# A change to a kernel

A Trainium2 kernel in raw Bass. Each change is traced through the code before it is run; then its result is given, and at the end why.

## The inputs

From the reference program:

~~~python
kernel_name = 'mk_gps_d1_gnn_r8_4f7cbd'
~~~

The reference program's inputs, by name, type and shape:

~~~text
x: float32 [6250, 256]
src: int32 [100000]
dst: int32 [100000]
edge_type_16: int32 [100000]
edge_weight1: float32 [100000, 1]
L0_gnn_weight: float32 [16, 256, 256]
L0_mix_Wqkv: float32 [256, 768]
L0_mix_Wproj: float32 [256, 256]
L0_mix_bproj: float32 [256]
L0_mix_ln_g: float32 [256]
L0_mix_ln_b: float32 [256]
L0_mix_Wg1: float32 [256, 64]
L0_mix_bg1: float32 [64]
L0_mix_Wg2: float32 [64, 256]
L0_mix_bg2: float32 [256]
L0_ffn_router_w: float32 [8, 256]
L0_ffn_w1: float32 [8, 256, 256]
L0_ffn_b1: float32 [8, 256]
L0_ffn_w2: float32 [8, 256, 256]
L0_ffn_b2: float32 [8, 256]
~~~

## The kernel

This version passes the check below. Parts that the changes do not touch are left out, as marked.

~~~python
from contextlib import ExitStack
import concourse.bass as bass
from concourse import mybir
ALU = mybir.AluOpType
ACT = mybir.ActivationFunctionType
AX = mybir.AxisListType
F32 = mybir.dt.float32
F32R = mybir.dt.float32r
I32 = mybir.dt.int32
U32 = mybir.dt.uint32
P = 128
EPS = 1e-5
HI, LO = 0, 1
PASSES = ((HI, HI), (LO, HI), (HI, LO))
class Tally:
    def __init__(self, sem):
        self.sem, self.n = sem, 0
    def inc(self, instruction):
        instruction.then_inc(self.sem, 1)
        self.n = self.n + 1
    def link(self, eng, instruction):
        self.inc(instruction)
        eng.wait_ge(self.sem, self.n)
def gps_layer(nc, x, src, dst, rel, norm, Wr, Wqkv, Wproj, bproj, ln_g, ln_b, Wg1, bg1, Wg2, bg2,
              router_w, w1, b1, w2, b2, out):
    N, C = x.shape
    E = src.shape[0]
    R = Wr.shape[0]
    X = router_w.shape[0]
    G = Wg1.shape[1]
    NT = -(-N // P)
    TAIL = N - (NT - 1) * P
    NP = NT // 2
    CC = C // P
    HEAD = C // 8
    NB = P // HEAD
    EPT = 16
    SUP = 4
    WIN = P
    STEP = 64
    SHIFT = 4
    TAIL_GROUPS = EPT // SUP + 1
    ER = 99
    EB = 8
    ET = ER * EB
    PAD_DST = -100000
    VW = P + 1
    KVW = C + CC * VW
    WC = 4
    AHEAD = 2 * X
    FAR = 1 << 19
    SLOTS = 7
    RING = 16
    assert N * EPT == E and NT == 2 * NP + 1 and NT % SLOTS == 0 and CC == 2
    assert -(-E // P) + SHIFT <= (8 * NP + TAIL_GROUPS) * SUP <= ET and 4 * EB * P == RING * C
    table = nc.dram_tensor("table", [NT * P * R, C], F32).ap()
    kv_d = nc.dram_tensor("kv_d", [NT, P, KVW], F32).ap()
    xt_d = nc.dram_tensor("xt_d", [NT, P, 2 * C], F32).ap()
    hg_d = nc.dram_tensor("hg_d", [NT, G, P], F32).ap()
    dsl_d = nc.dram_tensor("dsl_d", [P, ET], F32).ap()
    gnn_d = nc.dram_tensor("gnn_d", [NT * P, C], F32).ap()
    ctx = ExitStack()
    with ctx:
        def sb(name, shape, dt, where=ctx):
            return where.enter_context(nc.sbuf_tensor(name, shape, dt))
        def sem(name):
            return ctx.enter_context(nc.semaphore(name))
        xres = sb("xres", [P, NT, C], F32)
        wreg = sb("wreg", [P, 2, 4, CC, WC, C], F32R)
        raw = sb("raw", [P, 2, CC * WC * C], F32)
# ... lines 71 to 115 left out
        tt = sb("tt", [P, 2, CC, 2 * P], F32R, two)
# ... lines 117 to 120 left out
        bank = [ctx.enter_context(nc.psum_tensor(f"bank{b}", [P, 512], F32)) for b in range(8)]
# ... lines 122 to 137 left out
        lg = rs[:, 3088:3088 + 2 * X].rearrange("p (a e) -> p a e", a=2)
# ... lines 139 to 193 left out
        var2_ready = sem("var2_ready")
# ... lines 195 to 216 left out
        edge_add = sem("edge_add")
# ... lines 218 to 226 left out
        h_act = sem("h_act")
        h_hi = sem("h_hi")
        h_lo = sem("h_lo")
        y_mm = sem("y_mm")
        y_add = sem("y_add")
# ... lines 232 to 241 left out
        def halves(t):
            return t.bitcast(F32)
        def edge_window(q):
            first = (STEP * q - WIN // 2) % P
            return dbl[:, (P - first) % P:(P - first) % P + P]
        def window_parts(q):
            return [(0, 128, 0)] if q else [(64, 128, -1), (0, 64, 0)]
        def apart(eng):
            eng.sem_inc(waited[eng_names.index(eng.engine)], 1)
        def first_phase_over(eng):
            eng.wait_ge(gnn_mm, 8 * NT)
            eng.wait_ge(bias_in, NT)
            eng.wait_ge(kmax_up, NT)
            eng.wait_ge(hgt_cp, NT)
            eng.wait_ge(kv_cp, 2 * NT)
            for b, n in ((0, NP + 1), (1, NP)):
                eng.wait_ge(xt_st[b], 16 * n)
                eng.wait_ge(kv_st[b], 16 * n)
                eng.wait_ge(hg_st[b], 16 * n)
        def adds_before(i, u):
            return 6 * i + 3 * (u // 2) + 2 * (u % 2) - 1
        @block.sync
        def _(sp):
            sp.wait_ge(cleared, 1)
            for a, v in ((src_r, src), (rel_r, rel), (dst_r, dst), (norm_r, norm.rearrange("e a -> (e a)"))):
                a3 = a.rearrange("p (b e) -> p b e", b=EB)
                first = (ER - SHIFT) * P
                sp.dma_start(a3[SHIFT:ER, 0, :], v[0:first].rearrange("(p e) -> p e", e=P)).then_inc(edges_in, 16)
                mid = first + (EB - 2) * ER * P
                sp.dma_start(a3[:, 1:EB - 1, :], v[first:mid].rearrange("(b p e) -> p b e", p=ER, e=P)).then_inc(edges_in, 16)
# ... lines 272 to 310 left out
            def load_slots(i):
                for s in range(SLOTS):
                    if not isinstance(i, int) or i > 0:
                        sp.wait_ge(ctx_mm, SLOTS * (i - 1) + s + 1)
                    sp.dma_start(slot[:, s, :], kv_d[bass.ds(SLOTS * i + s, 1)].rearrange("a p f -> (a p) f")
                                 ).then_inc(kv_in[s], 16)
# ... lines 317 to 320 left out
            def load_pair(p, nt):
                if not isinstance(p, int) or p > 0:
                    sp.wait_ge(proj_mm, p)
                sp.dma_start(halves(xtp[:, 0:nt, :]), xt_d[bass.ds(2 * p, nt)].rearrange("a p f -> p a f")).then_inc(xtp_in, 16)
                sp.dma_start(hgp[:, 0:nt, :], hg_d[bass.ds(2 * p, nt)].rearrange("a p f -> p a f")).then_inc(xtp_in, 16)
            def store_pair(p, nt):
                sp.wait_ge(y_add, 2 * X * p + X * nt + AHEAD)
                if nt == 2:
                    sp.dma_start(out[0:NP * 2 * P].rearrange("(a p) c -> p a c", p=P)[:, bass.ds(2 * p, 2), :],
                                 xres[:, bass.ds(2 * p, 2), :]).then_inc(out_st, 16)
                else:
                    sp.dma_start(out[(NT - 1) * P:N, :], xres[0:TAIL, NT - 1, :]).then_inc(out_st, 16)
# ... lines 333 to 343 left out
        def _(pool):
# ... lines 345 to 363 left out
            def load_x(i):
                pool.dma_start(xres[:, bass.ds(2 * i, 2), :],
                               x[0:NP * 2 * P].rearrange("(a p) c -> p a c", p=P)[:, bass.ds(2 * i, 2), :]
                               ).then_inc(x_in, 16)
            def load_tail():
                pool.dma_start(xres[0:TAIL, NT - 1, :], x[(NT - 1) * P:N, :]).then_inc(x_in, 16)
# ... lines 370 to 448 left out
            def gathers(i, groups):
                for s in range(groups):
                    if s % 4 == 0:
                        for g in range(4):
                            if not isinstance(i, int) or i > 0:
                                pool.wait_ge(gath[g], 64 * (2 * i - 1 + s // 4))
                        n = min(4, groups - s) * SUP
                        pool.tensor_copy(idxcur[:, s * SUP:s * SUP + n],
                                         gidx[:, bass.ds((8 * i + s) * SUP, n)]).then_inc(idx_cur, 1)
                        pool.wait_ge(idx_cur, 2 * i + s // 4 + 1)
                    if s >= 4 or not isinstance(i, int) or i > 0:
                        pool.wait_ge(msg_lo, SUP * (8 * i + s - 3))
                        apart(pool)
                    for j in range(SUP):
                        pool.indirect_dma_start(
                            stg[:, (s % 4) * SUP + j, :], None, table,
                            bass.IndirectOffsetOnAxis(ap=idxcur[:, s * SUP + j:s * SUP + j + 1], axis=0),
                            bounds_check=NT * P * R - 1, oob_is_err=False).then_inc(gath[s % 4], 16)
                    if s == 0 and not (isinstance(i, int) and i < 2):
                        roots2(i - 2, 2)
            def roots2(p, nt):
                pool.wait_ge(var2_ready, 2 * p + nt)
                apart(pool)
                pc.link(pool, pool.tensor_scalar(ve[:, 0:nt], mv[:, 0:nt, 1], EPS, None, ALU.add))
                pool.tensor_tensor(rstd[:, 0:nt], ve[:, 0:nt], half[:, 0:nt], ALU.pow).then_inc(rstd2_ready, 1)
            gathers(0, 8)
            base = pc.n
            gathers(1, 8)
            with pool.Fori(2, NP) as i:
                pc.n = base + i - 2
                gathers(i, 8)
# ... lines 480 to 484 left out
        def _(act):
            chunks = [Wr[WC * n:WC * n + WC] for n in range(4)] + \
                     [w[WC * n:WC * n + WC] for w in (w1, w2) for n in range(2)]
            def load_chunk(n):
                for c in range(CC):
                    act.dma_start(raw[:, n % 2, :].rearrange("p (c r o) -> p c r o", c=CC, r=WC)[:, c],
                                  chunks[n].rearrange("r (c p) o -> p c r o", p=P)[:, c]).then_inc(raw_in[n % 2], 16)
            def split_hi(n):
                act.wait_ge(raw_in[n % 2], 32 * (n // 2 + 1))
                act.copy(wreg[:, HI, n % 4].rearrange("p c r o -> p (c r o)"), raw[:, n % 2, :]).then_inc(w_hi, 1)
# ... lines 495 to 515 left out
            def table_out(k, j):
                if j % 4 == 0:
                    if not isinstance(k, int) or k > 0:
                        act.wait_ge(tbl_st[j // 4], 16 * k)
                act.wait_ge(gnn_mm, 8 * k + j + 1)
                act.copy(stage[:, j // 4, (j % 4) * 512:(j % 4 + 1) * 512], bank[3 + j % 4][:]).then_inc(tbl_act, 1)
            def xt_high(k, i, b):
                act.wait_ge(xt_psum, k + 1)
                if not isinstance(i, int) or i > 0:
                    act.wait_ge(gnn_mm, 8 * k - 8)
                    act.wait_ge(xt_st[b], 16 * i)
                act.copy(xt[b][:, HI].rearrange("p c n -> p (c n)"), bank[0][:, 0:C]).then_inc(xt_hi, 1)
# ... lines 528 to 561 left out
            def exps(i):
                for s in range(SLOTS):
                    act.wait_ge(k_shift, SLOTS * i + s + 1)
                    act.activation(slot[:, s, 0:C], slot[:, s, 0:C], ACT.Exp).then_inc(k_exp, 1)
            with act.Fori(0, NT // SLOTS) as i:
                exps(i)
            act.wait_ge(setup_pe, 8)
            act.mul(wqc[:, HI].rearrange("p c n -> p (c n)"), bank[4][:], 0.5).then_inc(setup_act, 1)
            first_phase_over(act)
            def msgs(i, s, first):
                S = 8 * i + s
                act.wait_ge(gath[s % 4], 64 * (2 * i + s // 4 + 1))
                if s >= 2 or not first:
                    act.wait_ge(edge_mm, S - 1)
                for j in range(SUP):
                    act.activation(mh[:, (s % 2) * SUP + j, :], stg[:, (s % 4) * SUP + j, :], ACT.Copy,
                                   scale=nrm[:, bass.ds(SUP * S + j, 1)]).then_inc(msg_hi, 1)
            def cols2(t, n):
                return t.rearrange("p (c n) -> p c n", c=CC)[:, :, 0:n]
            def GATE(p, nt):
                act.wait_ge(gate_mm, p + 1)
                for c in range(CC):
                    act.activation(gate[:, c * 256:c * 256 + nt * P], bank[5][:, c * 256:c * 256 + nt * P], ACT.Tanh,
                                   bias=bg2h[:, c:c + 1], scale=0.5).then_inc(gate_act, 1)
                act.wait_ge(og_dve, p + 1)
                act.copy(og[:, HI, :, 0:nt * P], cols2(ogf, nt * P)).then_inc(og_hi, 1)
            def NORM(p, nt):
                act.wait_ge(shift_dve, 2 * p + 2)
                for a in range(nt):
                    xk = xres[:, bass.ds(2 * p + a, 1), :].rearrange("p a c -> p (a c)")
                    act.activation(tn[:, a, :], xk, ACT.Identity, bias=nmr[:, a:a + 1],
                                   scale=rstd[:, a:a + 1]).then_inc(tn_act, 1)
                for a in range(nt):
                    xk = xres[:, bass.ds(2 * p + a, 1), :].rearrange("p a c -> p (a c)")
                    act.activation(xk, xk, ACT.Identity, bias=nmr[:, a:a + 1],
                                   scale=rst1[:, a:a + 1]).then_inc(acc_act, 1)
            def TURN(p, nt):
                act.wait_ge(tt_mm, p + 1)
                act.copy(tt[:, HI, :, 0:nt * P], cols2(bank[5][:], nt * P)).then_inc(tt_hi, 1)
            def LOGIT(p, nt):
                act.wait_ge(gap_dve, p + 1)
                act.activation(th[:, 0:nt], dlt[:, 0:nt], ACT.Tanh, scale=0.5).then_inc(gap_act, 1)
            def COMBT(p, nt):
                act.wait_ge(ct_mm, p + 1)
                act.copy(ct[:, 0:nt * P], bank[5][0:X, 0:nt * P]).then_inc(ct_act, 1)
            def LAYER1(p, nt, e):
                T = X * p + e
                act.wait_ge(h_mm, T + 1)
                if e >= 2 or not isinstance(p, int) or p > 0:
                    act.wait_ge(h_lo, T - 1)
                for c in range(CC):
                    act.activation(hf[e % 2][:, c * 256:c * 256 + nt * P], bank[2 + e % 2][:, c * 256:c * 256 + nt * P],
                                   ACT.Gelu, bias=b1c[:, 2 * e + c:2 * e + c + 1]).then_inc(h_act, 1)
                act.wait_ge(h_act, 2 * T + 2)
                if e >= 2 or not isinstance(p, int) or p > 0:
                    act.wait_ge(y_mm, T - 1)
                act.copy(ht[e % 2][:, HI, :, 0:nt * P], cols2(hf[e % 2], nt * P)).then_inc(h_hi, 1)
            def slot_of(i, s, groups, p1, n1, p2, n2):
                if s == 0 and not isinstance(i, int):
                    act.activation(small[0:1, 120:121], small[0:1, 121:122], ACT.Gelu).then_inc(table_kept, 1)
                if s < groups:
                    msgs(i, s, isinstance(i, int) and i == 0)
                in_slot(s, p1, n1, p2, n2, GATE=GATE, NORM=NORM, TURN=TURN, LOGIT=LOGIT, COMBT=COMBT, LAYER1=LAYER1)
            run(act, slot_of, NP, TAIL_GROUPS)
        @block.vector
        def _(dve):
            ch = Tally(dve_chain)
            dve.sem_inc(y_add, AHEAD)
            dve.memset(src_r, 0)
            dve.memset(rel_r, 0)
            dve.memset(dst_r, PAD_DST)
            dve.memset(norm_r, 0.0).then_inc(cleared, 1)
# ... lines 634 to 686 left out
            def split_lo(n):
                dve.wait_ge(w_hi, n + 1)
                dve.tensor_tensor(wreg[:, LO, n % 4].rearrange("p c r o -> p (c r o)"), raw[:, n % 2, :],
                                  halves(wreg[:, HI, n % 4].rearrange("p c r o -> p (c r o)")),
                                  ALU.subtract).then_inc(w_lo, 1)
# ... lines 692 to 707 left out
            def table_out(k, j):
                if j % 4 == 1:
                    if not isinstance(k, int) or k > 0:
                        dve.wait_ge(tbl_st[j // 4], 16 * k)
                dve.wait_ge(gnn_mm, 8 * k + j + 1)
                dve.tensor_copy(stage[:, j // 4, (j % 4) * 512:(j % 4 + 1) * 512], bank[3 + j % 4][:]).then_inc(tbl_dve, 1)
            def xt_low(k, b):
                dve.wait_ge(xt_hi, k + 1)
                dve.tensor_tensor(xt[b][:, LO].rearrange("p c n -> p (c n)"), bank[0][:, 0:C],
                                  halves(xt[b][:, HI].rearrange("p c n -> p (c n)")), ALU.subtract).then_inc(xt_lo, 1)
# ... lines 718 to 757 left out
            def shifts(i):
                for s in range(SLOTS):
                    dve.wait_ge(kv_in[s], 16 * i + 16)
                    dve.tensor_tensor(slot[:, s, 0:C], slot[:, s, 0:C], kmb[:], ALU.subtract).then_inc(k_shift, 1)
# ... lines 762 to 805 left out
            with dve.Else():
                dve.sem_inc(dve_chain, 3 * ET)
            ch.n = ch.n + 3 * ET
            def msgs(i, s, first):
                S = 8 * i + s
                if s >= 2 or not first:
                    dve.wait_ge(edge_mm, S - 1)
                dve.tensor_tensor(sel[:, (s % 2) * SUP:(s % 2 + 1) * SUP, :],
                                  edge_window(s // 2 % 2).unsqueeze(1).to_broadcast([P, SUP, P]),
                                  dpr[:, bass.ds(SUP * S, SUP)].unsqueeze(2).to_broadcast([P, SUP, P]),
                                  ALU.is_equal).then_inc(sel_done, 1)
                for j in range(SUP):
                    m = (s % 2) * SUP + j
                    dve.wait_ge(msg_hi, SUP * S + j + 1)
                    dve.scalar_tensor_tensor(out=ml[:, m, :], in0=stg[:, (s % 4) * SUP + j, :],
                                             scalar=nrm[:, bass.ds(SUP * S + j, 1)], in1=halves(mh[:, m, :]),
                                             op0=ALU.mult, op1=ALU.subtract).then_inc(msg_lo, 1)
            def adds(i, u):
                dve.wait_ge(edge_mm, 8 * i + min(2 * u + 2, TAIL_GROUPS if isinstance(i, int) and i == NP else 8))
                if not (isinstance(i, int) and i == 0 and u == 0):
                    dve.wait_ge(edge_add, adds_before(i, u))
                for a, b, t in window_parts(u % 2):
                    if isinstance(i, int) and not 0 <= 2 * i + u // 2 + t < NT:
                        continue
                    xk = xres[a:b, bass.ds(2 * i + u // 2 + t, 1), :].rearrange("p a c -> p (a c)")
                    dve.tensor_tensor(xk, bank[u % 2][a:b, 0:C], xk, ALU.add).then_inc(edge_add, 1)
            def cols2(t, n):
                return t.rearrange("p (c n) -> p c n", c=CC)[:, :, 0:n]
            def GATE(p, nt):
                n = nt * P
                dve.wait_ge(gate_act, 2 * p + 2)
                dve.wait_ge(out_mm, p + 1)
                dve.scalar_tensor_tensor(out=cols2(ogf, n), in0=cols2(gate, n), scalar=1.0,
                                         in1=cols2(bank[4][:], n), op0=ALU.add, op1=ALU.mult).then_inc(og_dve, 1)
            def GATE_LOW(p, nt):
                dve.wait_ge(og_hi, p + 1)
                dve.tensor_tensor(og[:, LO, :, 0:nt * P], cols2(ogf, nt * P),
                                  halves(og[:, HI, :, 0:nt * P]), ALU.subtract).then_inc(og_lo, 1)
            def STATS(p, nt):
                xp = xres[:, bass.ds(2 * p, nt), :]
                dve.wait_ge(proj_mm, p + 1)
                ch.link(dve, dve.tensor_tensor(xp, bank[4][:].rearrange("p (a c) -> p a c", a=2)[:, 0:nt], xp, ALU.add))
                apart(dve)
                for a in range(nt):
                    ch.inc(dve.bn_stats(stats[:, a, :], xres[:, bass.ds(2 * p + a, 1), :].rearrange("p a c -> p (a c)")))
                dve.wait_ge(dve_chain, ch.n)
                apart(dve)
                for a in range(nt):
                    dve.bn_aggr(mv[:, a, :], stats[:, a, :]).then_inc(var2_ready, 1)
            def NORM(p, nt):
                dve.wait_ge(rstd2_ready, p + 1)
                dve.scalar_tensor_tensor(out=nmr[:, 0:nt], in0=mv[:, 0:nt, 0], scalar=-1.0, in1=rstd[:, 0:nt],
                                         op0=ALU.mult, op1=ALU.mult).then_inc(shift_dve, 1)
                dve.tensor_scalar(rst1[:, 0:nt], rstd[:, 0:nt], 1.0, None, ALU.add).then_inc(shift_dve, 1)
            def TURN_LOW(p, nt):
                dve.wait_ge(tt_hi, p + 1)
                dve.tensor_tensor(tt[:, LO, :, 0:nt * P], cols2(bank[5][:], nt * P),
                                  halves(tt[:, HI, :, 0:nt * P]), ALU.subtract).then_inc(tt_lo, 1)
            def LOGIT(p, nt):
                dve.wait_ge(logit_mm, p + 1)
                ch.link(dve, dve.tensor_copy(lg[:, 0:nt], bank[4][:, 0:nt * X].rearrange("p (a e) -> p a e", a=nt)))
                apart(dve)
                for a in range(nt):
                    ch.inc(dve.max(top[:, a, :], lg[:, a, :]))
                dve.wait_ge(dve_chain, ch.n)
                apart(dve)
                dve.tensor_tensor(dlt[:, 0:nt], top[:, 0:nt, 0], top[:, 0:nt, 1], ALU.subtract).then_inc(gap_dve, 1)
                for a in range(nt):
                    ch.inc(dve.max_index(smallu[:, a, :], top[:, a, :], lg[:, a, :]))
            def COMB(p, nt):
# ... lines 876 to 884 left out
                dve.wait_ge(dve_chain, ch.n)
                dve.wait_ge(y_add, 2 * X * p + AHEAD)
                dve.tensor_tensor(comb[:, 0:nt], cb2[:, 0:nt], lg[:, 0:nt], ALU.add).then_inc(comb_dve, 1)
            def BIAS2(p, nt):
                dve.wait_ge(b2_mm, p + 1)
                dve.wait_ge(acc_act, 2 * p + nt)
                xp = xres[:, bass.ds(2 * p, nt), :]
                dve.tensor_tensor(xp, bank[4][:].rearrange("p (a c) -> p a c", a=2)[:, 0:nt], xp,
                                  ALU.add).then_inc(b2_add, 1)
            def LOW(p, nt, e):
                n = nt * P
                dve.wait_ge(h_hi, X * p + e + 1)
                dve.tensor_tensor(ht[e % 2][:, LO, :, 0:n], cols2(hf[e % 2], n),
                                  halves(ht[e % 2][:, HI, :, 0:n]), ALU.subtract).then_inc(h_lo, 1)
            def ADD(p, nt, e):
                dve.wait_ge(y_mm, X * p + e + 1)
                if e == 0:
                    dve.wait_ge(b2_add, p + 1)
                else:
                    dve.wait_ge(y_add, 2 * X * p + nt * e + AHEAD)
                for a in range(nt):
                    xk = xres[:, bass.ds(2 * p + a, 1), :].rearrange("p a c -> p (a c)")
                    dve.scalar_tensor_tensor(out=xk, in0=bank[6 + e % 2][:, a * C:(a + 1) * C],
                                             scalar=comb[:, a, e:e + 1], in1=xk, op0=ALU.mult,
                                             op1=ALU.add).then_inc(y_add, 1)
            def slot_of(i, s, groups, p1, n1, p2, n2):
                if not isinstance(i, int) and s == 0:
                    ch.n = ch.base + CHAIN2 * (i - 2)
                if s < groups:
                    msgs(i, s, isinstance(i, int) and i == 0)
                if s == 0 and groups and not (isinstance(i, int) and i == 0):
                    adds(i - 1, 3)
                elif 0 < s <= groups and (s % 2 == 0 or s == groups):
                    adds(i, (s - 1) // 2)
                in_slot(s, p1, n1, p2, n2, GATE=GATE, GATE_LOW=GATE_LOW, STATS=STATS, NORM=NORM, TURN_LOW=TURN_LOW,
                        LOGIT=LOGIT, COMB=COMB, BIAS2=BIAS2, LOW=LOW, ADD=ADD)
            def before_loop():
                ch.base = ch.n
            def after_loop():
                ch.n = ch.base + CHAIN2 * (NP - 2)
            run(dve, slot_of, NP, TAIL_GROUPS, before_loop, after_loop)
        @block.tensor
        def _(pe):
# ... lines 928 to 951 left out
            def three(dst, stat, mov, k0=0, chunks=CC):
                n = 0
                for c in range(chunks):
                    for a, b in PASSES:
                        mm = pe.matmul(dst, stat(a, c), mov(b, c), start=(n == 0), stop=(n == 3 * chunks - 1))
                        n += 1
                return mm
            def turn(k, b):
                pe.wait_ge(xn_ready, k + 1)
                if not isinstance(k, int) or k > 0:
                    pe.wait_ge(xt_lo, k)
                for c in range(CC):
                    mm = pe.transpose(bank[0][:, c * P:(c + 1) * P], xn[b][:, c * P:(c + 1) * P], ident[:])
                mm.then_inc(xt_psum, 1)
            def relations(k, b, j):
                if j % 2 == 0:
                    if j >= 4 or not isinstance(k, int) or k > 0:
                        pe.wait_ge(tbl_act, 4 * k + j // 2 - 1)
                else:
                    if j >= 4 or not isinstance(k, int) or k > 0:
                        pe.wait_ge(tbl_dve, 4 * k + (j - 3) // 2)
                w = 2 * (j % 2)
                three(bank[3 + j % 4][:], lambda a, c: xt[b][:, a, c, :],
                      lambda h, c: wreg[:, h, j // 2, c, w:w + 2, :].rearrange("p r o -> p (r o)")).then_inc(gnn_mm, 1)
# ... lines 976 to 1010 left out
            def contexts(i, first, last):
                for s in range(SLOTS):
                    pe.wait_ge(k_exp, SLOTS * i + s + 1)
                    rows = TAIL if last and s == SLOTS - 1 else P
                    for c in range(CC):
                        mm = pe.matmul(bank[2 + c][:, 0:VW], slot[0:rows, s, c * P:(c + 1) * P],
                                       slot[0:rows, s, C + c * VW:C + (c + 1) * VW],
                                       start=(first and s == 0), stop=(last and s == SLOTS - 1))
                    mm.then_inc(ctx_mm, 1)
# ... lines 1020 to 1026 left out
                    mm = pe.matmul(bank[4][:, d * C + c * P:d * C + (c + 1) * P], wqt[:, c, d * P:(d + 1) * P],
                                   ctxbd[:, c, :], start=True, stop=True)
            mm.then_inc(setup_pe, 1)
            def edges(i, s, groups, first):
                S = 8 * i + s
                u = s // 2
                if s % 2 == 0 and (u >= 2 or not first):
                    pe.wait_ge(edge_add, adds_before(i, u - 1) if u else adds_before(i - 1, 3))
                pe.wait_ge(sel_done, S + 1)
                for j in range(SUP):
                    m = (s % 2) * SUP + j
                    pe.wait_ge(msg_lo, SUP * S + j + 1)
                    pe.matmul(bank[u % 2][:, 0:C], sel[:, m, :], mh[:, m, :], start=(s % 2 == 0 and j == 0), stop=False)
                    mm = pe.matmul(bank[u % 2][:, 0:C], sel[:, m, :], ml[:, m, :], start=False,
                                   stop=(j == SUP - 1 and (s % 2 == 1 or s == groups - 1)))
                mm.then_inc(edge_mm, 1)
            def OUT(p, nt):
                n = nt * P
                pe.wait_ge(xtp_in, 32 * p + 32)
                if not isinstance(p, int) or p > 0:
                    pe.wait_ge(b2_add, p)
                    pe.wait_ge(ct_act, p)
                for v in range(CC):
                    mm = three(bank[4][:, v * 256:v * 256 + n], lambda a, c: wqc[:, a, c, v * P:(v + 1) * P],
                               lambda h, c: xtp[:, 0:nt, h * C + c * P:h * C + (c + 1) * P])
                mm.then_inc(out_mm, 1)
                for v in range(CC):
                    mm = pe.matmul(bank[5][:, v * 256:v * 256 + n], wg2[:, v * P:(v + 1) * P],
                                   hgp[:, 0:nt, :].rearrange("p a n -> p (a n)"), start=True, stop=True)
                mm.then_inc(gate_mm, 1)
            def PROJ(p, nt):
                pe.wait_ge(og_lo, p + 1)
                for a in range(nt):
                    mm = three(bank[4][:, a * C:(a + 1) * C], lambda h, c: og[:, h, c, a * P:(a + 1) * P],
                               lambda h, c: wproj[:, h, c, :])
                mm.then_inc(proj_mm, 1)
            def TURN(p, nt):
                pe.wait_ge(tn_act, 2 * p + nt)
                for a in range(nt):
                    for c in range(CC):
                        mm = pe.transpose(bank[5][:, c * 256 + a * P:c * 256 + (a + 1) * P],
                                          tn[:, a, c * P:(c + 1) * P], ident[:])
                mm.then_inc(tt_mm, 1)
            def LOGIT(p, nt):
                pe.wait_ge(tt_lo, p + 1)
                for a in range(nt):
                    mm = three(bank[4][:, a * X:(a + 1) * X], lambda h, c: tt[:, h, c, a * P:(a + 1) * P],
                               lambda h, c: rwh[:, h, c, :])
                mm.then_inc(logit_mm, 1)
            def COMBT(p, nt):
                pe.wait_ge(comb_dve, p + 1)
                for a in range(nt):
                    mm = pe.transpose(bank[5][0:X, a * P:(a + 1) * P], comb[:, a, :], ident[:])
                mm.then_inc(ct_mm, 1)
            def BIAS2(p, nt):
                pe.wait_ge(ct_act, p + 1)
                pe.wait_ge(gap_dve, p + 1)
                for a in range(nt):
                    mm = pe.matmul(bank[4][:, a * C:(a + 1) * C], ct[:, a * P:(a + 1) * P], b2s[:],
                                   start=True, stop=True)
                mm.then_inc(b2_mm, 1)
            def LAYER1(p, nt, e):
                n = nt * P
                if e == 0:
                    pe.wait_ge(tt_lo, p + 1)
                if e >= 2 or not isinstance(p, int) or p > 0:
                    pe.wait_ge(h_act, 2 * (X * p + e) - 2)
                for v in range(CC):
                    mm = three(bank[2 + e % 2][:, v * 256:v * 256 + n],
                               lambda a, c: wreg[:, a, e // WC, c, e % WC, v * P:(v + 1) * P],
                               lambda h, c: tt[:, h, c, 0:n])
                mm.then_inc(h_mm, 1)
            def LAYER2(p, nt, e):
                pe.wait_ge(h_lo, X * p + e + 1)
                pe.wait_ge(y_add, 2 * X * p + (nt * (e - 1) if e else -2) + AHEAD)
                for a in range(nt):
                    mm = three(bank[6 + e % 2][:, a * C:(a + 1) * C], lambda h, c: ht[e % 2][:, h, c, a * P:(a + 1) * P],
                               lambda h, c: wreg[:, h, 2 + e // WC, c, e % WC, :])
                mm.then_inc(y_mm, 1)
            def slot_of(i, s, groups, p1, n1, p2, n2):
                in_slot(s, p1, n1, p2, n2, OUT=OUT, PROJ=PROJ, TURN=TURN, LOGIT=LOGIT, COMBT=COMBT, BIAS2=BIAS2,
                        LAYER1=LAYER1, LAYER2=LAYER2)
                if s < groups:
                    edges(i, s, groups, isinstance(i, int) and i == 0)
            pe.wait_ge(dve_chain, FLAG_READY)
            far = pe.value_load(flag[0:1, 0:1], min_val=0, max_val=NT * P * R)
            with pe.If(far > 0):
# ... lines 1114 to 1120 left out
EDGE_PREP = 13
WG1_READY = EDGE_PREP + 7
FLAG_READY = WG1_READY + 3
MIXW_READY = FLAG_READY + 3
CHAIN2 = 15
SLOTS_OF_PAIR = (
    ("-COMB", "-LAYER1 1", "-LOW 0", "-COMBT", "-LAYER2 0", "-LOW 1"),
    ("-LAYER1 2", "-BIAS2", "-LAYER2 1", "-ADD 0", "-LOW 2"),
    ("-LAYER1 3", "+OUT", "-LAYER2 2", "-ADD 1", "-LOW 3"),
    ("-LAYER1 4", "+GATE", "-LAYER2 3", "-ADD 2", "+GATE_LOW", "-LOW 4"),
    ("-LAYER1 5", "-LAYER2 4", "+PROJ", "-ADD 3", "-LOW 5"),
    ("-LAYER1 6", "+STATS", "-LAYER2 5", "-ADD 4", "+NORM", "-LOW 6"),
    ("-LAYER1 7", "+TURN", "-LAYER2 6", "-ADD 5", "+TURN_LOW", "-LOW 7"),
    ("-LAYER2 7", "-ADD 6", "+LOGIT", "+LAYER1 0", "-ADD 7"),
)
def in_slot(s, p1, n1, p2, n2, **steps):
    for entry in SLOTS_OF_PAIR[s]:
        name, *expert = entry[1:].split()
        p, nt = (p1, n1) if entry[0] == "+" else (p2, n2)
        if nt and name in steps:
            steps[name](p, nt, *map(int, expert))
def run(eng, slot_of, pairs, tail_groups, before_loop=None, after_loop=None):
    for s in range(8):
        slot_of(0, s, 8, None, 0, None, 0)
    for s in range(8):
        slot_of(1, s, 8, 0, 2, None, 0)
    if before_loop:
        before_loop()
    with eng.Fori(2, pairs) as i:
        for s in range(8):
            slot_of(i, s, 8, i - 1, 2, i - 2, 2)
    if after_loop:
        after_loop()
    for s in range(8):
        slot_of(pairs, s, tail_groups, pairs - 1, 2, pairs - 2, 2)
    for s in range(8):
        slot_of(pairs + 1, s, 0, pairs, 1, pairs - 1, 2)
    for s in range(8):
        slot_of(pairs + 2, s, 0, None, 0, pairs, 1)
_INS = ['x', 'src', 'dst', 'edge_type_16', 'edge_weight1', 'L0_gnn_weight', 'L0_mix_Wqkv', 'L0_mix_Wproj',
        'L0_mix_bproj', 'L0_mix_ln_g', 'L0_mix_ln_b', 'L0_mix_Wg1', 'L0_mix_bg1', 'L0_mix_Wg2', 'L0_mix_bg2',
        'L0_ffn_router_w', 'L0_ffn_w1', 'L0_ffn_b1', 'L0_ffn_w2', 'L0_ffn_b2']
def kernel(**inputs):
# ... lines 1164 to 1169 left out
    for name in _INS:
        a = _np.ascontiguousarray(inputs[name])
        arrays[f"in_{name}"] = a
        args.append(nc.dram_tensor(f"in_{name}", a.shape, _mybir.dt.from_np(a.dtype), kind="ExternalInput").ap())
    args.append(nc.dram_tensor("out_x", inputs["x"].shape, _mybir.dt.float32, kind="ExternalOutput").ap())
# ... lines 1175 to 1178 left out
~~~

## The check

Each version is built for the chip and then run in the instruction-level simulator with its race detector on. The run must end, and the outputs must be finite and agree with the reference within bounds. A version can fail by a data race, a semaphore race, a deadlock, NaN or inf, wrong values, a read of memory that it has not written, or a refusal by the build. The simulator fills memory that was never written with NaN and refuses most reads of bytes that still belong to an earlier tile.

## Change 1, to the kernel above

~~~diff
--- before.py
+++ after.py
@@ -258,6 +258,7 @@
                 eng.wait_ge(xt_st[b], 16 * n)
                 eng.wait_ge(kv_st[b], 16 * n)
                 eng.wait_ge(hg_st[b], 16 * n)
+        ALL_ADDS = 3 * NT
         def adds_before(i, u):
             return 6 * i + 3 * (u // 2) + 2 * (u % 2) - 1
         @block.sync
@@ -459,21 +460,21 @@
                     if s >= 4 or not isinstance(i, int) or i > 0:
                         pool.wait_ge(msg_lo, SUP * (8 * i + s - 3))
                         apart(pool)
+                    if s == 7 and not (isinstance(i, int) and i < 1):
+                        roots2(i - 1, 2)
                     for j in range(SUP):
                         pool.indirect_dma_start(
                             stg[:, (s % 4) * SUP + j, :], None, table,
                             bass.IndirectOffsetOnAxis(ap=idxcur[:, s * SUP + j:s * SUP + j + 1], axis=0),
                             bounds_check=NT * P * R - 1, oob_is_err=False).then_inc(gath[s % 4], 16)
-                    if s == 0 and not (isinstance(i, int) and i < 2):
-                        roots2(i - 2, 2)
             def roots2(p, nt):
                 pool.wait_ge(var2_ready, 2 * p + nt)
                 apart(pool)
                 pc.link(pool, pool.tensor_scalar(ve[:, 0:nt], mv[:, 0:nt, 1], EPS, None, ALU.add))
                 pool.tensor_tensor(rstd[:, 0:nt], ve[:, 0:nt], half[:, 0:nt], ALU.pow).then_inc(rstd2_ready, 1)
             gathers(0, 8)
+            gathers(1, 8)
             base = pc.n
-            gathers(1, 8)
             with pool.Fori(2, NP) as i:
                 pc.n = base + i - 2
                 gathers(i, 8)
@@ -568,21 +569,24 @@
             act.wait_ge(setup_pe, 8)
             act.mul(wqc[:, HI].rearrange("p c n -> p (c n)"), bank[4][:], 0.5).then_inc(setup_act, 1)
             first_phase_over(act)
-            def msgs(i, s, first):
+            def MSGS(i, s, groups):
+                if s >= groups:
+                    return
                 S = 8 * i + s
                 act.wait_ge(gath[s % 4], 64 * (2 * i + s // 4 + 1))
-                if s >= 2 or not first:
+                if s >= 2 or not isinstance(i, int) or i > 0:
                     act.wait_ge(edge_mm, S - 1)
                 for j in range(SUP):
                     act.activation(mh[:, (s % 2) * SUP + j, :], stg[:, (s % 4) * SUP + j, :], ACT.Copy,
                                    scale=nrm[:, bass.ds(SUP * S + j, 1)]).then_inc(msg_hi, 1)
             def cols2(t, n):
                 return t.rearrange("p (c n) -> p c n", c=CC)[:, :, 0:n]
-            def GATE(p, nt):
+            def GATE_ACT(p, nt):
                 act.wait_ge(gate_mm, p + 1)
                 for c in range(CC):
                     act.activation(gate[:, c * 256:c * 256 + nt * P], bank[5][:, c * 256:c * 256 + nt * P], ACT.Tanh,
                                    bias=bg2h[:, c:c + 1], scale=0.5).then_inc(gate_act, 1)
+            def GATE_HI(p, nt):
                 act.wait_ge(og_dve, p + 1)
                 act.copy(og[:, HI, :, 0:nt * P], cols2(ogf, nt * P)).then_inc(og_hi, 1)
             def NORM(p, nt):
@@ -595,13 +599,13 @@
                     xk = xres[:, bass.ds(2 * p + a, 1), :].rearrange("p a c -> p (a c)")
                     act.activation(xk, xk, ACT.Identity, bias=nmr[:, a:a + 1],
                                    scale=rst1[:, a:a + 1]).then_inc(acc_act, 1)
-            def TURN(p, nt):
+            def TURN_HI(p, nt):
                 act.wait_ge(tt_mm, p + 1)
                 act.copy(tt[:, HI, :, 0:nt * P], cols2(bank[5][:], nt * P)).then_inc(tt_hi, 1)
-            def LOGIT(p, nt):
+            def WEIGHT(p, nt):
                 act.wait_ge(gap_dve, p + 1)
                 act.activation(th[:, 0:nt], dlt[:, 0:nt], ACT.Tanh, scale=0.5).then_inc(gap_act, 1)
-            def COMBT(p, nt):
+            def COMBT_ACT(p, nt):
                 act.wait_ge(ct_mm, p + 1)
                 act.copy(ct[:, 0:nt * P], bank[5][0:X, 0:nt * P]).then_inc(ct_act, 1)
             def LAYER1(p, nt, e):
@@ -619,9 +623,8 @@
             def slot_of(i, s, groups, p1, n1, p2, n2):
                 if s == 0 and not isinstance(i, int):
                     act.activation(small[0:1, 120:121], small[0:1, 121:122], ACT.Gelu).then_inc(table_kept, 1)
-                if s < groups:
-                    msgs(i, s, isinstance(i, int) and i == 0)
-                in_slot(s, p1, n1, p2, n2, GATE=GATE, NORM=NORM, TURN=TURN, LOGIT=LOGIT, COMBT=COMBT, LAYER1=LAYER1)
+                in_slot(i, s, groups, p1, n1, p2, n2, MSGS=MSGS, GATE_ACT=GATE_ACT, GATE_HI=GATE_HI, NORM=NORM,
+                        TURN_HI=TURN_HI, WEIGHT=WEIGHT, COMBT_ACT=COMBT_ACT, LAYER1=LAYER1)
             run(act, slot_of, NP, TAIL_GROUPS)
         @block.vector
         def _(dve):
@@ -806,9 +809,11 @@
             with dve.Else():
                 dve.sem_inc(dve_chain, 3 * ET)
             ch.n = ch.n + 3 * ET
-            def msgs(i, s, first):
+            def MSGS(i, s, groups):
+                if s >= groups:
+                    return
                 S = 8 * i + s
-                if s >= 2 or not first:
+                if s >= 2 or not isinstance(i, int) or i > 0:
                     dve.wait_ge(edge_mm, S - 1)
                 dve.tensor_tensor(sel[:, (s % 2) * SUP:(s % 2 + 1) * SUP, :],
                                   edge_window(s // 2 % 2).unsqueeze(1).to_broadcast([P, SUP, P]),
@@ -829,6 +834,14 @@
                         continue
                     xk = xres[a:b, bass.ds(2 * i + u // 2 + t, 1), :].rearrange("p a c -> p (a c)")
                     dve.tensor_tensor(xk, bank[u % 2][a:b, 0:C], xk, ALU.add).then_inc(edge_add, 1)
+            def WINDOW(i, s, groups):
+                if s == 0 and not (isinstance(i, int) and i == 0):
+                    adds(i - 1, 3)
+                elif 0 < s <= groups:
+                    adds(i, (s - 1) // 2)
+            def LAST_WINDOW(i, s, groups):
+                if groups == s:
+                    WINDOW(i, s, groups)
             def cols2(t, n):
                 return t.rearrange("p (c n) -> p c n", c=CC)[:, :, 0:n]
             def GATE(p, nt):
@@ -844,6 +857,7 @@
             def STATS(p, nt):
                 xp = xres[:, bass.ds(2 * p, nt), :]
                 dve.wait_ge(proj_mm, p + 1)
+                dve.wait_ge(edge_add, ALL_ADDS if isinstance(p, int) and p == NP else adds_before(p + 1, 1))
                 ch.link(dve, dve.tensor_tensor(xp, bank[4][:].rearrange("p (a c) -> p a c", a=2)[:, 0:nt], xp, ALU.add))
                 apart(dve)
                 for a in range(nt):
@@ -852,7 +866,7 @@
                 apart(dve)
                 for a in range(nt):
                     dve.bn_aggr(mv[:, a, :], stats[:, a, :]).then_inc(var2_ready, 1)
-            def NORM(p, nt):
+            def SHIFT(p, nt):
                 dve.wait_ge(rstd2_ready, p + 1)
                 dve.scalar_tensor_tensor(out=nmr[:, 0:nt], in0=mv[:, 0:nt, 0], scalar=-1.0, in1=rstd[:, 0:nt],
                                          op0=ALU.mult, op1=ALU.mult).then_inc(shift_dve, 1)
@@ -861,9 +875,9 @@
                 dve.wait_ge(tt_hi, p + 1)
                 dve.tensor_tensor(tt[:, LO, :, 0:nt * P], cols2(bank[5][:], nt * P),
                                   halves(tt[:, HI, :, 0:nt * P]), ALU.subtract).then_inc(tt_lo, 1)
-            def LOGIT(p, nt):
+            def TOP(p, nt):
                 dve.wait_ge(logit_mm, p + 1)
-                ch.link(dve, dve.tensor_copy(lg[:, 0:nt], bank[4][:, 0:nt * X].rearrange("p (a e) -> p a e", a=nt)))
+                ch.link(dve, dve.tensor_copy(lg[:, 0:nt], bank[5][:, 0:nt * X].rearrange("p (a e) -> p a e", a=nt)))
                 apart(dve)
                 for a in range(nt):
                     ch.inc(dve.max(top[:, a, :], lg[:, a, :]))
@@ -885,9 +899,9 @@
                 dve.wait_ge(dve_chain, ch.n)
                 dve.wait_ge(y_add, 2 * X * p + AHEAD)
                 dve.tensor_tensor(comb[:, 0:nt], cb2[:, 0:nt], lg[:, 0:nt], ALU.add).then_inc(comb_dve, 1)
-            def BIAS2(p, nt):
+            def BIAS2_ADD(p, nt):
                 dve.wait_ge(b2_mm, p + 1)
-                dve.wait_ge(acc_act, 2 * p + nt)
+                dve.wait_ge(y_add, 2 * X * p + nt * 6 + AHEAD)
                 xp = xres[:, bass.ds(2 * p, nt), :]
                 dve.tensor_tensor(xp, bank[4][:].rearrange("p (a c) -> p a c", a=2)[:, 0:nt], xp,
                                   ALU.add).then_inc(b2_add, 1)
@@ -899,6 +913,8 @@
             def ADD(p, nt, e):
                 dve.wait_ge(y_mm, X * p + e + 1)
                 if e == 0:
+                    dve.wait_ge(acc_act, 2 * p + nt)
+                elif e == 6:
                     dve.wait_ge(b2_add, p + 1)
                 else:
                     dve.wait_ge(y_add, 2 * X * p + nt * e + AHEAD)
@@ -910,14 +926,9 @@
             def slot_of(i, s, groups, p1, n1, p2, n2):
                 if not isinstance(i, int) and s == 0:
                     ch.n = ch.base + CHAIN2 * (i - 2)
-                if s < groups:
-                    msgs(i, s, isinstance(i, int) and i == 0)
-                if s == 0 and groups and not (isinstance(i, int) and i == 0):
-                    adds(i - 1, 3)
-                elif 0 < s <= groups and (s % 2 == 0 or s == groups):
-                    adds(i, (s - 1) // 2)
-                in_slot(s, p1, n1, p2, n2, GATE=GATE, GATE_LOW=GATE_LOW, STATS=STATS, NORM=NORM, TURN_LOW=TURN_LOW,
-                        LOGIT=LOGIT, COMB=COMB, BIAS2=BIAS2, LOW=LOW, ADD=ADD)
+                in_slot(i, s, groups, p1, n1, p2, n2, MSGS=MSGS, WINDOW=WINDOW, LAST_WINDOW=LAST_WINDOW, GATE=GATE,
+                        GATE_LOW=GATE_LOW, STATS=STATS, SHIFT=SHIFT, TURN_LOW=TURN_LOW, TOP=TOP, COMB=COMB,
+                        BIAS2_ADD=BIAS2_ADD, LOW=LOW, ADD=ADD)
             def before_loop():
                 ch.base = ch.n
             def after_loop():
@@ -1027,10 +1038,12 @@
                     mm = pe.matmul(bank[4][:, d * C + c * P:d * C + (c + 1) * P], wqt[:, c, d * P:(d + 1) * P],
                                    ctxbd[:, c, :], start=True, stop=True)
             mm.then_inc(setup_pe, 1)
-            def edges(i, s, groups, first):
+            def SUMS(i, s, groups):
+                if s >= groups:
+                    return
                 S = 8 * i + s
                 u = s // 2
-                if s % 2 == 0 and (u >= 2 or not first):
+                if s % 2 == 0 and (u >= 2 or not isinstance(i, int) or i > 0):
                     pe.wait_ge(edge_add, adds_before(i, u - 1) if u else adds_before(i - 1, 3))
                 pe.wait_ge(sel_done, S + 1)
                 for j in range(SUP):
@@ -1043,13 +1056,14 @@
             def OUT(p, nt):
                 n = nt * P
                 pe.wait_ge(xtp_in, 32 * p + 32)
-                if not isinstance(p, int) or p > 0:
-                    pe.wait_ge(b2_add, p)
-                    pe.wait_ge(ct_act, p)
                 for v in range(CC):
                     mm = three(bank[4][:, v * 256:v * 256 + n], lambda a, c: wqc[:, a, c, v * P:(v + 1) * P],
                                lambda h, c: xtp[:, 0:nt, h * C + c * P:h * C + (c + 1) * P])
                 mm.then_inc(out_mm, 1)
+            def GATES(p, nt):
+                n = nt * P
+                if not isinstance(p, int) or p > 0:
+                    pe.wait_ge(gap_dve, p)
                 for v in range(CC):
                     mm = pe.matmul(bank[5][:, v * 256:v * 256 + n], wg2[:, v * P:(v + 1) * P],
                                    hgp[:, 0:nt, :].rearrange("p a n -> p (a n)"), start=True, stop=True)
@@ -1070,7 +1084,7 @@
             def LOGIT(p, nt):
                 pe.wait_ge(tt_lo, p + 1)
                 for a in range(nt):
-                    mm = three(bank[4][:, a * X:(a + 1) * X], lambda h, c: tt[:, h, c, a * P:(a + 1) * P],
+                    mm = three(bank[5][:, a * X:(a + 1) * X], lambda h, c: tt[:, h, c, a * P:(a + 1) * P],
                                lambda h, c: rwh[:, h, c, :])
                 mm.then_inc(logit_mm, 1)
             def COMBT(p, nt):
@@ -1080,7 +1094,8 @@
                 mm.then_inc(ct_mm, 1)
             def BIAS2(p, nt):
                 pe.wait_ge(ct_act, p + 1)
-                pe.wait_ge(gap_dve, p + 1)
+                if not isinstance(p, int) or p < NP:
+                    pe.wait_ge(var2_ready, 2 * (p + 1) + (1 if isinstance(p, int) and p == NP - 1 else 2))
                 for a in range(nt):
                     mm = pe.matmul(bank[4][:, a * C:(a + 1) * C], ct[:, a * P:(a + 1) * P], b2s[:],
                                    start=True, stop=True)
@@ -1104,10 +1119,8 @@
                                lambda h, c: wreg[:, h, 2 + e // WC, c, e % WC, :])
                 mm.then_inc(y_mm, 1)
             def slot_of(i, s, groups, p1, n1, p2, n2):
-                in_slot(s, p1, n1, p2, n2, OUT=OUT, PROJ=PROJ, TURN=TURN, LOGIT=LOGIT, COMBT=COMBT, BIAS2=BIAS2,
-                        LAYER1=LAYER1, LAYER2=LAYER2)
-                if s < groups:
-                    edges(i, s, groups, isinstance(i, int) and i == 0)
+                in_slot(i, s, groups, p1, n1, p2, n2, SUMS=SUMS, OUT=OUT, GATES=GATES, PROJ=PROJ, TURN=TURN,
+                        LOGIT=LOGIT, COMBT=COMBT, BIAS2=BIAS2, LAYER1=LAYER1, LAYER2=LAYER2)
             pe.wait_ge(dve_chain, FLAG_READY)
             far = pe.value_load(flag[0:1, 0:1], min_val=0, max_val=NT * P * R)
             with pe.If(far > 0):
@@ -1124,21 +1137,28 @@
 MIXW_READY = FLAG_READY + 3
 CHAIN2 = 15
 SLOTS_OF_PAIR = (
-    ("-COMB", "-LAYER1 1", "-LOW 0", "-COMBT", "-LAYER2 0", "-LOW 1"),
-    ("-LAYER1 2", "-BIAS2", "-LAYER2 1", "-ADD 0", "-LOW 2"),
-    ("-LAYER1 3", "+OUT", "-LAYER2 2", "-ADD 1", "-LOW 3"),
-    ("-LAYER1 4", "+GATE", "-LAYER2 3", "-ADD 2", "+GATE_LOW", "-LOW 4"),
-    ("-LAYER1 5", "-LAYER2 4", "+PROJ", "-ADD 3", "-LOW 5"),
-    ("-LAYER1 6", "+STATS", "-LAYER2 5", "-ADD 4", "+NORM", "-LOW 6"),
-    ("-LAYER1 7", "+TURN", "-LAYER2 6", "-ADD 5", "+TURN_LOW", "-LOW 7"),
-    ("-LAYER2 7", "-ADD 6", "+LOGIT", "+LAYER1 0", "-ADD 7"),
+    ("-LOW 0", "*MSGS", "-LAYER1 1", "-TOP", "*WINDOW", "-LAYER2 0", "-LOW 1", "+OUT", "*SUMS"),
+    ("-WEIGHT", "-COMB", "-ADD 0", "*MSGS", "+GATES", "+GATE_ACT", "-LAYER1 2", "-LAYER2 1", "-LOW 2", "+GATE",
+     "*SUMS"),
+    ("-ADD 1", "+GATE_HI", "+GATE_LOW", "*MSGS", "*WINDOW", "-LAYER1 3", "-LAYER2 2", "-LOW 3", "+PROJ", "*SUMS"),
+    ("-ADD 2", "+STATS", "*MSGS", "-LAYER1 4", "-LAYER2 3", "-LOW 4", "-COMBT", "*SUMS"),
+    ("-ADD 3", "-COMBT_ACT", "*MSGS", "*WINDOW", "-LAYER1 5", "-LAYER2 4", "+SHIFT", "-LOW 5", "*SUMS"),
+    ("-ADD 4", "+NORM", "*MSGS", "*LAST_WINDOW", "-LAYER1 6", "-LAYER2 5", "-LOW 6", "-BIAS2", "*SUMS"),
+    ("-ADD 5", "-BIAS2_ADD", "*MSGS", "*WINDOW", "+TURN", "-LAYER1 7", "+TURN_HI", "-LAYER2 6", "-LOW 7", "*SUMS"),
+    ("+TURN_LOW", "-ADD 6", "*MSGS", "-LAYER2 7", "+LOGIT", "+LAYER1 0", "-ADD 7", "*SUMS"),
 )
-def in_slot(s, p1, n1, p2, n2, **steps):
+def in_slot(i, s, groups, p1, n1, p2, n2, **steps):
     for entry in SLOTS_OF_PAIR[s]:
         name, *expert = entry[1:].split()
-        p, nt = (p1, n1) if entry[0] == "+" else (p2, n2)
-        if nt and name in steps:
-            steps[name](p, nt, *map(int, expert))
+        if name not in steps:
+            continue
+        if entry[0] == "*":
+            if groups:
+                steps[name](i, s, groups)
+        else:
+            p, nt = (p1, n1) if entry[0] == "+" else (p2, n2)
+            if nt:
+                steps[name](p, nt, *map(int, expert))
 def run(eng, slot_of, pairs, tail_groups, before_loop=None, after_loop=None):
     for s in range(8):
         slot_of(0, s, 8, None, 0, None, 0)
~~~

### Trace

1. The hunks in order.
 - `ALL_ADDS = 3 * NT` is a new constant for `edge_add`.
 - Pool: `roots2` moves from s == 0 (pair i-2) to s == 7 (pair i-1), and `base` is taken after `gathers(1, 8)`. It touches `ve`, `rstd`, `rstd2_ready` and the `pc` count.
 - Act: `msgs` becomes `MSGS`, GATE splits into `GATE_ACT` and `GATE_HI`, and several steps are renamed.
 - Dve: `WINDOW` and `LAST_WINDOW` wrap `adds`. STATS gains an `edge_add` wait. TOP reads bank 5. `BIAS2_ADD` waits on `y_add` instead of `acc_act`. ADD 0 waits on `acc_act`, and ADD 6 on `b2_add`.
 - PE: `edges` becomes `SUMS`, OUT loses its waits on `b2_add` and `ct_act`, GATES waits on `gap_dve`, LOGIT writes bank 5, and BIAS2 trades `gap_dve` for `var2_ready`.
 - The step table and `in_slot` are rewritten.

2. Does the Pool count still hold? `roots2` makes one `pc` increment. `gathers(1, 8)` now contains `roots2(0, 2)`, so `base` includes it. Trip 2 starts at `base`, trip 3 at base+1, and trip NP-1 runs `roots2(NP-2)`. With five tail groups s == 7 is not reached, so the remaining roots come from the tail, whose lines are left out. Can Pool stall? At s == 7 it has passed `msg_lo >= 4 * (8i + 4)`, met by MSGS of slot 3, which Dve issues after STATS in that slot. The SHIFT of slot 4 waits for `rstd2_ready`; messages 4 to 6 are gathered already. No cycle.

3. Is `edge_add` counted correctly? `adds(0,0)` gives 1, then 1, 2, 1: 5 before trip 1, equal to `adds_before(1,0)` = 5. STATS(p) waits for `adds_before(p+1, 1)` = 6p+7, the count after `adds(p+1, 0)`, which Dve issues in slot 2 by `elif 0 < s <= groups`. STATS is in slot 3. In the tail trip, slots 0, 2, 4 and 5 add (NP-1,3), (NP,0), (NP,1) and (NP,2), where the last one skips tile 2NP+1. The total is 6NP-1+2+1+1 = 6NP+3 = 3·NT. `ALL_ADDS` agrees.

4. Bank 4 without OUT's waits: can OUT(p), trip p+1 slot 0, overwrite something unread? LAYER2 0 of pair p-1 stands before it on PE and waits `y_add >= 16(p-1) - 2 + AHEAD`, so ADD 6 of pair p-2 has finished. ADD 6 waited `b2_add >= p-1`, so `BIAS2_ADD`(p-2) had finished. STATS(p-1) is finished by way of `tn_act`, which TURN(p-1) waits for. BIAS2(q) waits `var2_ready >= 2(q+1)+2`, or 2NP+1 at q = NP-1, after STATS(q+1) read bank 4. Bank 4 closes.

5. Bank 5: GATES(p) waits `gap_dve >= p`, so TOP(p-1) has read the logits. COMBT(p-1), slot 3, follows PROJ(p) on PE, whose `og_lo` wait leads through `og_hi`, `og_dve` and `gate_act` to the end of `GATE_ACT`(p). TURN(p), slot 6, follows BIAS2(p-1), slot 5, with its `ct_act >= p`. LOGIT waits `tt_lo`, after both readers of the turned tile. Each reuse is ordered.

6. The single scratch buffers: SHIFT(p) rewrites `nmr` and `rst1`, read by NORM(p-1). ADD 0 of p-1, in slot 1, waits `acc_act >= 2(p-1)+nt`, before slot 4. `roots2(p)` rewrites `rstd` only after `var2_ready` of STATS(p), which Dve issues after TURN_LOW(p-1); that waited `tt_hi`, hence `tt_mm` and `tn_act`. Ordered.

7. The accumulation order over `xres`: ADD 0 after `acc_act`, ADD 1 to 5 each on `y_add`. `BIAS2_ADD` waits `y_add >= 16p + 6nt + AHEAD`, and ADD 6 waits `b2_add`. ADD 7 waits `y_add` at 7nt. The store waits for 8nt, so it includes the bias. For p = NP, nt = 1, the values are 16NP+6+16 and 16NP+8+16. Consistent.

8. What else did ADD 0's old wait carry? ADD reads `scalar=comb[:, a, e:e + 1]`. Its writer is COMB's last line, `dve.tensor_tensor(comb[:, 0:nt], cb2[:, 0:nt], lg[:, 0:nt], ALU.add).then_inc(comb_dve, 1)`, on the same engine. Formerly ADD 0 waited `b2_add >= p+1`. That came after `b2_mm`, BIAS2's `ct_act`, COMBT_ACT's `ct_mm`, and COMBT's `comb_dve >= p+1`. The write of `comb` was therefore complete before the read.

9. Now trip 2, slot 1 has Dve run `"-COMB", "-ADD 0"` for pair 0. `"-WEIGHT"` is Act's, and the two are neighbours. ADD 0 waits `y_mm >= 1` and `acc_act >= 2`. Does either imply `comb_dve >= 1`? `y_mm` = 1 comes from LAYER2 0 in PE's slot 0, which waits `h_lo >= 1` and `y_add >= 14`, the latter met by the initial 16. COMBT, the PE consumer of `comb_dve`, comes only in slot 3. `acc_act` = 2 comes from NORM(0) in trip 1 slot 5. Both can be met before COMB begins.

10. Does a wait inside COMB close it? Part of COMB is left out, but its printed end places the `dve_chain` and `y_add` waits before the write of `comb`; neither can cover that write. Nothing between it and ADD 0's `scalar_tensor_tensor` waits for `comb_dve`. Is the Vector queue's order enough? The Trainium skill's VectorE page says the per-op drain does not make a same-engine read-after-write safe, and that a small per-partition scalar operand used by the next op is read stale without a semaphore. Here `comb[:, 0, 0:1]` is exactly that operand. The same gap recurs for every pair, including p = NP.

11. Is the read of `comb` in ADD 1 also exposed? It waits `y_add` from ADD 0, which completes behind COMB on the FIFO engine, so the first hazard is the one at ADD 0. Remaining neighbours: GATE then GATE_LOW passes through `og_hi`, `BIAS2_ADD` then ADD 6 through `b2_add`, TOP then its maxima through `dve_chain`. These have waits.

12. Weighing: counts, banks and cross-engine progress hold in the printed lines, and no cycle appears. The unordered read of `comb` by ADD 0 right after COMB's write is certain from the program's structure on every schedule, first for pair 0 in trip 2. Stale weights could also give wrong values, but the detector should meet the missing order first. The forecast is a data race on `comb` in SBUF.

Verdict before the run: it fails with a data race (chance of passing: 4 in 100).

### Result

The version failed with a data race.

~~~text
RaceCondition: Single-core race (core 0)
READ(raw) without proper synchronization with prior op WRITE(raw) which is DVE instruction #723, but this READ is only synchronized with DVE instructions through #722.
Prior Instruction I-2981 : DVE TensorTensor wait:S[y_add]>=R[DVE_tmp_2978] out=[dt.float32@raw_set+3072:[[4096, 128], [1, 16]]] in=[dt.float32@raw_set+3136:[[4096, 128], [1, 16]], dt.float32@raw_set+3088:[[4096, 128], [1, 16]]] op=AluOpType.add  update:S[comb_dve]++1
Current Instruction I-2994 : DVE TensorScalarPtr out=[dt.float32@xres_set:R[DVE_tmp_2992][[12544, 128], [1, 256]]] in=[dt.float32@bank6_set:[[512, 128], [1, 256]], dt.float32@raw_set+3072:[[4096, 128], [1, 1]], dt.float32@xres_set:R[DVE_tmp_2992][[12544, 128], [1, 256]]] op0=AluOpType.mult reverse0=False op1=AluOpType.add reverse1=False apply_transpose=False is_tensor_scalar_addr=False is_scalar_tensor_tensor=True is_tensor_tensor_scan=False negate_second_output=False  update:S[y_add]++1
~~~

## Trying a fix

Steps 8 to 10 found it: I-2981, DVE #723, is COMB's write at `raw_set+3072`; I-2994 is ADD 0's scalar read there, synchronized only through #722. ADD 0 must wait `comb_dve` to p + 1, which also covers the later ADDs of the pair.

~~~diff
--- before.py
+++ after.py
@@ -915,4 +915,5 @@
                 if e == 0:
                     dve.wait_ge(acc_act, 2 * p + nt)
+                    dve.wait_ge(comb_dve, p + 1)
                 elif e == 6:
                     dve.wait_ge(b2_add, p + 1)
~~~

COMB increments `comb_dve` once per pair, before ADD 0 in the Vector queue, so p + 1 counts exactly this pair's write and cannot block on later work. The next increment follows the wait. Semaphore totals and the slot order stay unchanged. The remaining risk is a fault that the first one hid, in the bank hand-overs or in the left-out lines of COMB and the Pool tail; the printed waits look closed. Chance of passing: 90 in 100.

The patched version passed the check.

The run confirms that with the `comb_dve` wait the whole version passes, though the patched version was not run on a chip. The patch cures the fault and keeps the new slot order; it gives up only the overlap of ADD 0 with COMB's write, which the data forbids. The same wait could stand just after COMB's last line. No hunk was tested alone, and the forecast's caution about COMB and the Pool tail concerned left-out lines.

## Why change 1 failed

Queue order does not make a same-engine read-after-write safe, as the check's message and the Trainium skill's VectorE page show. Before the change, ADD 0's `b2_add` wait led back through BIAS2 and COMBT to the write of `comb`; the change moved that wait to ADD 6. A chip could read stale weights when the two other waits are already met.

The trace in hindsight. The forecast was right, and by the right cause. Steps 8 to 10 decided it, and the pass with one added wait bears them out.

Step 3 is false in "5 before trip 1": `adds(0, 3)` is issued in slot 0 of trip 1, so 1 + 1 + 2 = 4 adds stand before that trip, and 5 is the count after that slot's add. The total 6NP + 3 = 3·NT holds.

Step 2 left the tail's roots to omitted lines, and step 10 relied on COMB's printed end only. The patched version keeps every other hunk, so its pass agrees with the bank, `edge_add` and progress arguments under this check, without testing each argument apart.

To carry over. When a wait is moved to a later step or replaced, follow its old chain back and list every operand it covered. An operand written earlier on the same Vector queue, such as a small per-partition scalar, still needs a wait that covers its write, directly or through a chain of other waits, or an explicit drain.
